# A change to a kernel

A Trainium2 kernel in Tile for eight cores. Each change is traced through the code before it is run; then its result is given, and at the end why.

## The kernel

This version passes the check below. Parts that the changes do not touch are left out, as marked.

~~~python
import contextlib
import math
import numpy as np
import concourse.bass as bass
import concourse.tile as tile
from concourse import mybir
from concourse.libnrt import PhysicalAddress
from concourse.kernels.custom_comms import subchip_allgather
from concourse.kernels.custom_comms.operand import DstId, remote_transfer
F32 = mybir.dt.float32
BF = mybir.dt.bfloat16
U8 = mybir.dt.uint8
# ... lines 13 to 17 left out
GROUPS = [list(range(8))]
N_ARMS = subchip_allgather.NODE * (1 if subchip_allgather.plan(4, 0) == subchip_allgather.plan(4, 1) else 4)
D = 1024
KT = 8
HD = 32
# ... lines 23 to 34 left out
def kernel(tc, ins, outs):
    nc = tc.nc
    out = outs[0]
    S, V, A, P, T = nc.sync, nc.vector, nc.scalar, nc.gpsimd, nc.tensor
    ident_np = np.eye(128, dtype=np.float32)
    tab = np.zeros((8, 128, 18), np.float32)
    for r in range(8):
        row = (r % 4) * 128 + np.arange(128)
        for R in range(8):
            tab[r, :, R] = float(R // 4 == r // 4)
            tab[r, :, 8 + R] = float(R == 4 * (r // 4))
        tab[r, :, 16] = (row < VL) / (VL * 1024.0)
# ... lines 47 to 54 stand in the diff
        ap_ = es.enter_context(tc.tile_pool(name="attn", bufs=3))
# ... lines 56 to 64 stand in the diff
                if len(flight) >= IN_FLIGHT:
                    tc.add_manual_dep(
                        d.ins, flight[-IN_FLIGHT].ins.name,
                        mybir.DependencyInfo(mybir.DependencyClass.Sync, mybir.DependencyReason.DATA),
# ... lines 69 to 76 stand in the diff
                    for k in range(0, 4, 2):
                        ld(t[:, 4 * n + k:4 * n + k + 2, :], v[:, n, k:k + 2])
            else:
                v = ap.rearrange("(k p) c -> p k c", p=128)
# ... lines 81 to 90 stand in the diff
        wTf = early[:, 7168:8192]
        wT = wTf.rearrange("p (k n) -> p k n", k=KT)
        q2u = early2[:, 0:4096].bitcast(U8).rearrange("p (k n) -> p k n", k=KT)
        wo_raw = early2[:, 4096:5120]
        kvo = early2[:, 5120:6144]
        q1b = early2[:, 6144:7168]
# ... lines 97 to 134 stand in the diff
        gwl = cp.tile([128, 6], BF, name="gwl")
        ld(gwl[:, 0:3], ins["L1_ffn_gate_w"][D:D + 1, :].to_broadcast([128, 3]), gate=False)
        ld(gwl[:, 3:6], ins["L1_ffn_gate_b"][None, :].to_broadcast([128, 3]), gate=False)
        b1r = cp.tile([24, 128], BF, name="b1r")
# ... lines 139 to 182 stand in the diff
            hT = xp.tile([128, KT, 128], BF, name="hT")
            pt = p1.tile([128, KT, 128], BF, name="pt", tag="b1")
            for n in range(2):
                for k in range(4):
                    T.transpose(pt[:, 4 * n + k, :], h[:, n * 512 + k:(n + 1) * 512:4], ident[:])
            if scale is None:
                V.tensor_copy(hT[:, 0:4, :], pt[:, 0:4, :])
                A.copy(hT[:, 4:8, :], pt[:, 4:8, :])
            else:
# ... lines 192 to 202 stand in the diff
        V.tensor_scalar(q1u[:], x_bf[:], qa[:, 0:1], qa[:, 1:2], ALU.mult, ALU.add)
        V.tensor_scalar(q1b[:], q1u[:], sc[:, 5:6], None, ALU.subtract)
        q1T = xp.tile([128, KT, 128], BF, name="hT")
# ... lines 206 to 260 stand in the diff
                T.matmul(ps_kv[:, g * 256:(g + 1) * 256], lhsT=wkv[:, 0, k, g * 128:(g + 1) * 128],
                         rhs=cT[:, k, :], start=k == 0, stop=k == KT - 1)
        for t in range(2):
# ... lines 264 to 270 stand in the diff
            for arm in tc.SwitchCoreId([mybir.EngineType.Pool], n=N_ARMS):
                me = subchip_allgather.plan(4, arm.node_id_4 & 1)[arm.pa.phys]
                cc.remote_dma_fused([
                    remote_transfer(
                        dst_ids=[DstId(rid=PhysicalAddress.from_phys(w.dst).rid, pnc=PhysicalAddress.from_phys(w.dst).pnc)],
                        dma_engine_mask=w.engines, remote_sem=cc.sems[0].sem, src=kvo, dst=kvs[:, me.rank, :])
# ... lines 277 to 315 stand in the diff
                for k in range(4):
                    for e in range(2):
                        T.matmul(pd[64 * e:64 * e + 64, j, :], lhsT=ldn[:, n, 2 * j + e, k, :], rhs=h1T[:, 4 * n + k, :],
                                 start=n + k == 0, stop=n + k == 4)
        pc = p1.tile([128, 64], F32, name="pc", tag="b1")
        T.matmul(pc[:], lhsT=ones_f[0:1, :], rhs=plall[0:1].rearrange("p r f -> p (r f)"), start=True, stop=True)
        lg = sp.tile([128, 8, 8], F32, name="lg")
        V.tensor_tensor(lg[:], pc[:].rearrange("p (r e) -> p e r", e=8), same_b[:, None, :].to_broadcast([128, 8, 8]), ALU.mult)
        ls = sp.tile([128, 8], F32, name="ls")
        V.reduce_sum(ls[:], lg[:], axis=AX.X)
        nmx = sp.tile([128, 1], F32, name="nmx")
        V.tensor_reduce(nmx[:], ls[:], AX.X, ALU.max, negate=True)
        ce = sp.tile([128, 8], F32, name="ce")
        cs = sp.tile([128, 1], F32, name="cs")
        A.activation(ce[:], ls[:], AF.Exp, bias=nmx[:], accum_out=cs[:])
        cr = sp.tile([128, 1], F32, name="cr")
        V.reciprocal(cr[:], cs[:])
        cf = sp.tile([128, 4], F32, name="cf")
        for hh in range(2):
            q = slice(64 * hh, 64 * hh + 64)
# ... lines 336 to 380 stand in the diff
                    ps = p2.tile([128, D], F32, name="psM", tag="b2")
                    for n in range(2):
                        T.matmul(ps[:, n * 512:(n + 1) * 512], lhsT=Q2[u][64 * i:64 * i + 64, j, :],
                                 rhs=K2[u][64 * i:64 * i + 64, n * 512:(n + 1) * 512], start=True, stop=True)
                    V.tensor_reduce(nms[u][:, j, i:i + 1], ps[:], AX.X, ALU.max, negate=True)
            else:
                pool, tag = (p2, "b2") if u == 0 and j % 2 else (pm, "m2")
                ps = pool.tile([128, 2, 512], F32, name="psM", tag=tag)
                for i in range(2):
                    T.matmul(ps[:, i, :], lhsT=Q2[u][64 * i:64 * i + 64, j, :],
                             rhs=K2[u][64 * i:64 * i + 64].rearrange("p (r c) -> p r c", r=4)[:, :, 0:128],
                             start=True, stop=True)
                V.tensor_reduce(nms[u][:, j, :], ps[:], AX.X, ALU.max, negate=True)
        def put_max(u, shift):
            V.tensor_scalar(m4z[u][:, :, 32:128:64], nms[u][:], shift, None, ALU.add)
            pt = p1.tile([128, 4, 128], F32, name="ptm", tag="b1")
            for j in range(4):
                T.matmul(pt[:, j, :], lhsT=m4z[u][:, j, :], rhs=ident[:], start=True, stop=True)
            V.tensor_tensor(Qm[u][:], pt[:], Q2[u][:], ALU.add)
        def attention(full, shift, ps_o):
            OT = xp.tile([128, KT, 128], BF, name="hT")
# ... lines 402 to 445 stand in the diff
        V.tensor_reduce(okr[:, 0:1], sums[:].rearrange("p u x -> p (u x)"), AX.X, ALU.min)
        V.tensor_reduce(okr[:, 1:2], sums[:].rearrange("p u x -> p (u x)"), AX.X, ALU.max)
        okf = sp.tile([128, 2], BF, name="okf")
        V.tensor_scalar(okf[:, 0:1], okr[:, 0:1], SUM_LO, None, ALU.is_ge)
        V.tensor_scalar(okf[:, 1:2], okr[:, 1:2], SUM_HI, None, ALU.is_le)
        pok = p1.tile([1, 2], F32, name="pok", tag="b1")
        T.matmul(pok[:], lhsT=ones_bf[:, 0:1], rhs=okf[:], start=True, stop=True)
        okt = sp.tile([1, 1], F32, name="okt")
        V.reduce_sum(okt[:], pok[:], axis=AX.X)
        oki = sp.tile([1, 1], I32, name="oki")
        V.tensor_copy(oki[:], okt[:])
# ... lines 457 to 498 stand in the diff
        gb = sp.tile([128, 5, 8], F32, name="gb")
        V.tensor_tensor(gb[:, 0:2], gv[:, 0:2], same_b[:, None, :].to_broadcast([128, 2, 8]), ALU.mult)
        V.tensor_tensor(gb[:, 2:5], gv[:, 2:5], first_b[:, None, :].to_broadcast([128, 3, 8]), ALU.mult)
        vts = sp.tile([128, 5], F32, name="vts")
        V.reduce_sum(vts[:], gb[:], axis=AX.X)
        rat = sp.tile([128, 1], F32, name="rat")
        V.tensor_scalar(rat[:], vts[:, 0:1], 1e-8, None, ALU.add)
        V.reciprocal(rat[:], rat[:])
        V.tensor_tensor(rat[:], rat[:], vts[:, 1:2], ALU.mult)
# ... lines 508 to 537 left out
        V.scalar_tensor_tensor(rk[:, 0:1], gt[:, 0:1], -1.0, gt[:, 1:2], ALU.mult, ALU.subtract)
        V.tensor_scalar(rk[:, 0:1], rk[:, 0:1], 2.0, None, ALU.add)
        V.scalar_tensor_tensor(rk[:, 1:2], gt[:, 0:1], 1.0, gt[:, 2:3], ALU.add, ALU.subtract)
        V.tensor_tensor(rk[:, 2:3], gt[:, 1:2], gt[:, 2:3], ALU.add)
        cgt = sp.tile([128, 2, 3], F32, name="cgt")
        V.tensor_scalar(cgt[:, 0, :], rk[:], 0.0, wv[:, 0:1], ALU.is_equal, ALU.mult)
        V.tensor_scalar(cgt[:, 1, :], rk[:], 1.0, wv[:, 1:2], ALU.is_equal, ALU.mult)
        cg = sp.tile([128, 3], F32, name="cg")
        V.tensor_tensor(cg[:], cgt[:, 0, :], cgt[:, 1, :], ALU.add)
# ... lines 547 to 561 stand in the diff
            s = slice(c * CH, (c + 1) * CH)
            pf = p2.tile([128, CH], F32, name="pf", tag="b2")
            T.matmul(pf[:], lhsT=identf[:], rhs=x3[:, s], start=True, stop=False)
            T.matmul(pf[:], lhsT=cTb[:], rhs=b2[:, s], start=False, stop=False)
            for e in range(3):
                for k in range(KT):
                    T.matmul(pf[:], lhsT=acts[e][:, k, :], rhs=w2[e][:, k, s], start=False, stop=e == 2 and k == KT - 1)
            V.tensor_copy(ofin[:, s], pf[:])
            with tc.collective(replica_groups=GROUPS, shared_outs=[oall[:, :, s]], sems=1, stream="o") as cc:
                inc = cc.remote_dma_broadcast_einops(oall[:, :, s], ofin[:, s], remote_sem=cc.sems[0], repeat="R p f -> S p R f")
                cc.wait_inc(cc.sems[0], inc, acquire=[oall[:, :, s]])
            S.dma_start(out=ov[:, :, s], in_=oall[:, :, s])
~~~

## The check

Each version is built for the chip and then run in the instruction-level simulator with its race detector on. The run must end, and the outputs must be finite and agree with the reference within bounds. A version can fail by a data race, a semaphore race, a deadlock, NaN or inf, wrong values, a read of memory that it has not written, or a refusal by the build. The simulator fills memory that was never written with NaN and refuses most reads of bytes that still belong to an earlier tile. Tile gives a tile its slot at its first write; tiles of one tag take their slots in the order in which the code first writes them, while other ready work may be reordered; a deadlock over slots is found when the kernel is built. The race detector takes semaphore waits and drains, with what follows from them, as order. Queue order serves between TensorE's matmuls and transposes, except in the row-tile case below; on another engine it does not order a compute instruction's write after an earlier compute instruction's read, whatever the distance. It also counts as data races, when nothing orders them, two engines on one PSUM bank and 32-partition quadrant, reads included; two matmuls from different row tiles of one tiling mode into one bank and quadrant; and two Pool instructions in which different Q7 cores both read or both write the same 16 partitions, the cores being counted from each operand's start partition. A wait on an engine's compute instruction covers its earlier compute instructions. Most reads of SBUF or PSUM bytes last written under another tensor's name are refused, padding included.

## Change 1, to the kernel above

~~~diff
--- before.py
+++ after.py
@@ -47,8 +47,8 @@
         tab[r, :, 17] = (row >= VL) / ((512 - VL) * 1024.0)
     ident_d = nc.inline_tensor(ident_np, name="ident_np")
     tab_d = nc.inline_tensor(tab.reshape(8 * 128, 18), name="tab_np")
+    ENG = mybir.EngineType
     with contextlib.ExitStack() as es:
-        wp = es.enter_context(tc.tile_pool(name="wp", bufs=8))
         cp = es.enter_context(tc.tile_pool(name="cp", bufs=1))
         xp = es.enter_context(tc.tile_pool(name="xp", bufs=2))
         sp = es.enter_context(tc.tile_pool(name="sp", bufs=2))
@@ -56,9 +56,11 @@
         p2 = es.enter_context(tc.tile_pool(name="p2", bufs=2, space=PSUM))
         pm = es.enter_context(tc.tile_pool(name="pm", bufs=1, space=PSUM))
         p1 = es.enter_context(tc.tile_pool(name="p1", bufs=2, space=PSUM))
-        pidg = nc.gpsimd.partition_id()
-        pidt = nc.tensor.partition_id()
+        es.enter_context(tc.manual_schedule(engines={ENG.PE, ENG.DVE, ENG.Activation, ENG.Pool, ENG.SP}))
         flight = []
+        slots = [cp.tile([128, KT * D], BF, name=f"slot{i}") for i in range(8)]
+        def wide(i):
+            return slots[i][:].rearrange("p (k n) -> p k n", k=KT)
         def ld(dst, src, gate=True):
             d = S.dma_start(out=dst, in_=src)
             if gate:
@@ -69,8 +71,8 @@
                         reason="bounded loads in flight")
                 flight.append(d)
             return d
-        def load_w(name, ap, interleaved):
-            t = wp.tile([128, KT, D], BF, name=name, tag="w")
+        def load_w(slot, ap, interleaved):
+            t = wide(slot)
             if interleaved:
                 v = ap.rearrange("(n p k) c -> p n k c", n=2, k=4)
                 for n in range(2):
@@ -81,10 +83,10 @@
                 for k in range(0, KT, 2):
                     ld(t[:, k:k + 2, :], v[:, k:k + 2])
             return t
-        early = wp.tile([128, 8 * D], BF, name="early", tag="w")
-        craw = wp.tile([128, KT, D], BF, name="craw", tag="w")
-        q2 = wp.tile([128, KT, D], BF, name="q2", tag="w")
-        early2 = wp.tile([128, 8 * D], BF, name="early2", tag="w")
+        early = slots[0]
+        craw = wide(1)
+        q2 = wide(2)
+        early2 = slots[3]
         wkv = early[:, 0:4096].rearrange("p (a k n) -> p a k n", a=2, k=KT)
         cT = early[:, 4096:6144].rearrange("p (k n) -> p k n", k=KT)
         lwq = early[:, 6144:7168]
@@ -97,38 +99,40 @@
         q1u = early2[:, 7168:7680].bitcast(U8)
         sc_bf = cp.tile([128, 8], BF, name="sc_bf")
         x_bf = cp.tile([128, D], BF, name="x_bf")
+        def ld_scale(eng, i, nm):
+            eng.dma_start(out=sc_bf[:, 4 + i:5 + i], in_=ins[nm][None, :].to_broadcast([128, 1]))
         ld(x_bf[:], ins["x"][0])
-        for i, nm in enumerate(("L0_xattn_x1_scale", "L0_xattn_x1_zp", "L0_xattn_x2_scale", "L0_xattn_x2_zp")):
-            (A, P)[i // 2].dma_start(out=sc_bf[:, 4 + i:5 + i], in_=ins[nm][None, :].to_broadcast([128, 1]))
+        ld_scale(A, 2, "L0_xattn_x2_scale")
+        ld_scale(A, 3, "L0_xattn_x2_zp")
+        ld_scale(A, 0, "L0_xattn_x1_scale")
+        ld_scale(S, 1, "L0_xattn_x1_zp")
+        ident = cp.tile([128, 128], BF, name="ident")
+        P.dma_start(out=ident[:], in_=ident_d[:, :])
         cv = ins["ctx_4096"][0].rearrange("(k p) n -> p k n", p=128)
         for k in range(KT):
             ld(craw[:, k, :], cv[:, k])
-        ident = cp.tile([128, 128], BF, name="ident")
-        P.dma_start(out=ident[:], in_=ident_d[:, :])
+            if k == 5:
+                for i, nm in enumerate(("g_xattn", "g_ffn")):
+                    ld(sc_bf[:, 2 * i:2 * i + 2], ins[nm][None, :].to_broadcast([128, 2]), gate=False)
         ld(wo_raw[:], ins["L0_ffn_W_org"][:, :])
         for a, nm in enumerate(("L1_xattn_Wk", "L1_xattn_Wv")):
             for k in range(0, KT, 4):
                 ld(wkv[:, a, k:k + 4], ins[nm].rearrange("(k p) n -> p k n", p=128)[:, k:k + 4])
-        for i, nm in enumerate(("g_xattn", "g_ffn")):
-            ld(sc_bf[:, 2 * i:2 * i + 2], ins[nm][None, :].to_broadcast([128, 2]), gate=False)
-        tabs = cp.tile([128, 18], F32, name="tabs")
-        P.dma_start(out=tabs[:], in_=tab_d[bass.ds(pidg * 128, 128), :])
-        same_b, first_b, vtm = tabs[:, 0:8], tabs[:, 8:16], tabs[:, 16:18]
         lkeys = cp.tile([8, 128], BF, name="lkeys")
         ld(lkeys[:], ins["L0_ffn_lora_keys"][:, :], gate=False)
         ld(lwq[:], ins["L0_ffn_Wq"][:, :])
-        wTall = wp.tile([128, 8, KT * 128], BF, name="wTall", tag="w")
-        lora = wp.tile([128, 2, KT, 512], BF, name="lora", tag="w")
-        ldv = ins["L0_ffn_lora_down"].rearrange("e (n p k) r -> p n e k r", n=2, k=4)
-        lupv = ins["L0_ffn_lora_up"].rearrange("e r n -> (e r) n").rearrange("(j p) n -> p j n", p=128)
-        lup = lora[:, 1].rearrange("p k n -> p (k n)").rearrange("p (j n) -> p j n", j=4)
+        wTall = slots[4][:].rearrange("p (r f) -> p r f", r=8)
+        lora = slots[5][:].rearrange("p (a k n) -> p a k n", a=2, k=KT)
+        ldv = ins["L0_ffn_lora_down"].rearrange("e (n p k) r -> p n e (k r)", n=2, k=4)
         ldn = lora[:, 0].rearrange("p k n -> p (k n)").rearrange("p (n e k r) -> p n e k r", n=2, e=8, k=4)
         for n in range(2):
             for e in range(0, 8, 4):
-                ld(ldn[:, n, e:e + 4].rearrange("p e k r -> p e (k r)"), ldv[:, n, e:e + 4].rearrange("p e k r -> p e (k r)"))
-        for j in range(0, 4, 1):
+                ld(ldn[:, n, e:e + 4].rearrange("p e k r -> p e (k r)"), ldv[:, n, e:e + 4])
+        lupv = ins["L0_ffn_lora_up"].rearrange("e r n -> (e r) n").rearrange("(j p) n -> p j n", p=128)
+        lup = lora[:, 1].rearrange("p k n -> p (k n)").rearrange("p (j n) -> p j n", j=4)
+        for j in range(4):
             ld(lup[:, j], lupv[:, j])
-        wq = load_w("wq", ins["L1_xattn_Wq"], True)
+        wq = load_w(6, ins["L1_xattn_Wq"], True)
         gw_bf = cp.tile([128, KT, 3], BF, name="gw_bf")
         ld(gw_bf[:].rearrange("p (n k) c -> p n (k c)", n=2),
            ins["L1_ffn_gate_w"][0:D, :].rearrange("(n p k) c -> p n (k c)", n=2, k=4), gate=False)
@@ -139,44 +143,62 @@
         ld(b1r[:], ins["L1_ffn_b1"].rearrange("e (k p) -> (e k) p", p=128), gate=False)
         b2 = cp.tile([3, D], BF, name="b2")
         ld(b2[:], ins["L1_ffn_b2"][:, :], gate=False)
+        wqp = wide(7)
+        K2 = [cp.tile([128, D], BF, name=f"K2_{u}") for u in range(4)]
+        V2 = cp.tile([128, KT, 8, HD + 1], BF, name="V2")
+        m4z = [cp.tile([128, 4, 128], BF, name=f"m4z{u}") for u in range(4)]
+        Q2 = [cp.tile([128, 4, 128], BF, name=f"Q2_{u}") for u in range(4)]
+        Qm = [cp.tile([128, 4, 128], BF, name=f"Qm_{u}") for u in range(4)]
+        ones_bf = cp.tile([128, 128], BF, name="ones_bf")
+        ones_f = cp.tile([128, 128], F32, name="ones_f")
         nhalf = cp.tile([128, 1], F32, name="nhalf")
+        pay = cp.tile([8, 2, 8], F32, name="pay")
+        junk = cp.tile([128, D], BF, name="junk")
+        V.memset(m4z[0][:], 0.0)
+        V.memset(ones_bf[:], 1.0)
         V.memset(nhalf[:], -0.5)
-        ones_bf = cp.tile([128, 128], BF, name="ones_bf")
-        V.memset(ones_bf[:], 1.0)
-        ones_f = cp.tile([128, 128], F32, name="ones_f")
+        V.memset(pay[:], 0.0)
         V.memset(ones_f[:], 1.0)
-        pay = cp.tile([8, 2, 8], F32, name="pay")
-        V.memset(pay[:], 0.0)
-        sc = cp.tile([128, 8], F32, name="sc")
-        V.tensor_copy(sc[:, 4:8], sc_bf[:, 4:8])
-        rs = cp.tile([128, 2], F32, name="rs")
-        V.reciprocal(rs[:, 0:2], sc[:, 4:8:2])
+        for u in range(1, 4):
+            V.memset(m4z[u][:], 0.0)
+        for u in range(2):
+            for i in range(2):
+                V.memset(Q2[u][64 * i + 32:64 * i + 64], 0.0)
+        A.activation(junk[:, 0:1], ones_f[:, 0:1], AF.Exp)
+        warm = pm.tile([128, 512], F32, name="warm", tag="m2")
+        for _ in range(14):
+            T.matmul(warm[:], lhsT=ones_bf[:], rhs=m4z[0][:].rearrange("p j q -> p (j q)"), start=True, stop=True)
         identf = cp.tile([128, 128], F32, name="identf")
-        def gemm(ps, hT, w, first=True, last=True):
-            for n in range(2):
-                for k in range(KT):
-                    T.matmul(ps[:, n * 512:(n + 1) * 512], lhsT=hT[:, k, :], rhs=w(k, n),
-                             start=first and k == 0, stop=last and k == KT - 1)
-        def stats(src):
-            st = sp.tile([128, 2, 6], F32, name="st")
-            for i in range(2):
-                V.bn_stats(st[:, i, :], src[:, i * 512:(i + 1) * 512])
+        tabs = cp.tile([128, 18], F32, name="tabs")
+        same_b, first_b, vtm = tabs[:, 0:8], tabs[:, 8:16], tabs[:, 16:18]
+        def bn(src, st, i):
+            V.bn_stats(st[:, i, :], src[:, i * 512:(i + 1) * 512])
+        def stats_end(st):
             mv = sp.tile([128, 2], F32, name="mv")
             V.bn_aggr(mv[:], st[:])
             ve = sp.tile([128, 1], F32, name="ve")
             V.tensor_scalar(ve[:], mv[:, 1:2], 1e-5, None, ALU.add)
             rstd = sp.tile([128, 1], F32, name="rstd")
             P.tensor_tensor(rstd[:], ve[:], nhalf[:], ALU.pow)
+            return mv, rstd
+        def neg_mean(mv, rstd):
             nmr = sp.tile([128, 1], F32, name="nmr")
             V.tensor_scalar(nmr[:], mv[:, 0:1], rstd[:], -1.0, ALU.mult, ALU.mult)
-            return mv, rstd, nmr
-        def layer_norm(ps, name):
+            return nmr
+        def normalise(src, mv, rstd, nmr):
+            h = xp.tile([128, D], BF, name="h")
+            V.tensor_scalar(h[:, 0:512], src[:, 0:512], mv[:, 0:1], rstd[:], ALU.subtract, ALU.mult)
+            A.activation(h[:, 512:D], src[:, 512:D], AF.Identity, scale=rstd[:], bias=nmr[:])
+            return h
+        def layer_norm(ps, mid=None):
             xt = xp.tile([128, D], F32, name="xres")
+            st = sp.tile([128, 2, 6], F32, name="st")
             A.copy(xt[:, 0:512], ps[:, 0:512])
-            mv, rstd, nmr = stats(ps)
-            h = xp.tile([128, D], BF, name="h")
-            V.tensor_scalar(h[:, 0:512], ps[:, 0:512], mv[:, 0:1], rstd[:], ALU.subtract, ALU.mult)
-            A.activation(h[:, 512:D], ps[:, 512:D], AF.Identity, scale=rstd[:], bias=nmr[:])
+            bn(ps, st, 0)
+            bn(ps, st, 1)
+            mv, rstd = stats_end(st)
+            nmr = neg_mean(mv, rstd)
+            h = normalise(ps, mv, rstd, nmr)
             A.copy(xt[:, 512:D], ps[:, 512:D])
             return xt, h, rstd, nmr
         def transpose_h(h, scale=None):
@@ -192,11 +214,30 @@
                 V.tensor_scalar(hT[:, 0:4, :], pt[:, 0:4, :], scale, None, ALU.mult)
                 A.activation(hT[:, 4:8, :], pt[:, 4:8, :], AF.Copy, scale=scale)
             return hT
-        def residual(ps, xt, stop=False):
+        def residual(ps, xt):
             for n in range(2):
                 s = slice(n * 512, (n + 1) * 512)
-                T.matmul(ps[:, s], lhsT=identf[:], rhs=xt[:, s], start=True, stop=stop)
-        _, rstd, nmr = stats(x_bf)
+                T.matmul(ps[:, s], lhsT=identf[:], rhs=xt[:, s], start=True, stop=False)
+        st = sp.tile([128, 2, 6], F32, name="st")
+        bn(x_bf, st, 0)
+        bn(x_bf, st, 1)
+        sc = cp.tile([128, 8], F32, name="sc")
+        rs = cp.tile([128, 2], F32, name="rs")
+        V.tensor_copy(sc[:, 6:8], sc_bf[:, 6:8])
+        V.reciprocal(rs[:, 1:2], sc[:, 6:7])
+        def quant(k, eng):
+            if eng is A:
+                A.activation(q2u[:, k, :], craw[:, k, :], AF.Identity, scale=rs[:, 1:2], bias=sc[:, 7:8])
+            else:
+                P.tensor_scalar(q2u[:, k, :], craw[:, k, :], rs[:, 1:2], sc[:, 7:8], ALU.mult, ALU.add)
+        def center(k):
+            V.tensor_scalar(q2[:, k, :], q2u[:, k, :], sc[:, 7:8], None, ALU.subtract)
+        mv, rstd = stats_end(st)
+        quant(0, A)
+        quant(1, P)
+        V.tensor_copy(sc[:, 4:6], sc_bf[:, 4:6])
+        V.reciprocal(rs[:, 0:1], sc[:, 4:5])
+        nmr = neg_mean(mv, rstd)
         qa = sp.tile([128, 2], F32, name="qa")
         V.tensor_scalar(qa[:, 0:1], rstd[:], rs[:, 0:1], None, ALU.mult)
         V.tensor_scalar(qa[:, 1:2], nmr[:], rs[:, 0:1], sc[:, 5:6], ALU.mult, ALU.add)
@@ -206,55 +247,69 @@
         pt = p1.tile([128, KT, 128], BF, name="pt", tag="b1")
         for k in range(KT):
             T.transpose(pt[:, k, :], q1b[:, k * 128:(k + 1) * 128], ident[:])
+        quant(2, A)
+        quant(3, P)
+        center(0)
         V.tensor_copy(q1T[:, 0:4, :], pt[:, 0:4, :])
         A.copy(q1T[:, 4:8, :], pt[:, 4:8, :])
-        for k in range(KT):
-            if k % 2 == 0:
-                A.activation(q2u[:, k, :], craw[:, k, :], AF.Identity, scale=rs[:, 1:2], bias=sc[:, 7:8])
-            else:
-                P.tensor_scalar(q2u[:, k, :], craw[:, k, :], rs[:, 1:2], sc[:, 7:8], ALU.mult, ALU.add)
-            V.tensor_scalar(q2[:, k, :], q2u[:, k, :], sc[:, 7:8], None, ALU.subtract)
+        center(1)
+        quant(4, A)
+        quant(5, P)
+        center(2)
+        center(3)
+        quant(6, A)
+        quant(7, P)
+        P.dma_start(out=identf[:], in_=ident_d[:, :])
+        pidg = nc.gpsimd.partition_id()
+        P.dma_start(out=tabs[:], in_=tab_d[bass.ds(pidg * 128, 128), :])
+        pidt = nc.tensor.partition_id()
+        kk = (pidt % 4) * 2
+        ps_a = p2.tile([128, D], F32, name="ps_a", tag="b2")
+        def g1(k):
+            for n in range(2):
+                T.matmul(ps_a[:, n * 512:(n + 1) * 512], lhsT=q1T[:, k, :], rhs=q2[:, k, n * 512:(n + 1) * 512],
+                         start=k == 0, stop=k == KT - 1)
+        center(4)
+        for k in range(5):
+            g1(k)
+        pt = p1.tile([128, KT, 128], BF, name="pt", tag="b1")
+        for n in range(2):
+            for k in range(4):
+                T.transpose(pt[:, 4 * n + k, :], wo_raw[:, n * 512 + k:(n + 1) * 512:4], ident[:])
+        A.copy(wT[:], pt[:])
+        center(5)
+        center(6)
+        center(7)
+        g1(5)
+        g1(6)
+        cts = []
+        for t in range(2):
+            pt = p1.tile([128, KT, 128], BF, name="pt", tag="b1")
+            for k in range(KT):
+                T.transpose(pt[:, k, :], craw[:, bass.ds(kk + t, 1), k * 128:(k + 1) * 128].rearrange("p a n -> p (a n)"), ident[:])
+            A.copy(cT[:, :, t * 128:(t + 1) * 128], pt[:])
+            if t == 0:
+                g1(7)
         V.tensor_copy(sc[:, 0:4], sc_bf[:, 0:4])
         tg = cp.tile([128, 4], F32, name="tg")
         A.activation(tg[:], sc[:, 0:4], AF.Tanh)
         c1 = cp.tile([128, 1], F32, name="c1")
         V.tensor_scalar(c1[:], tg[:, 0:1], sc[:, 4:5], sc[:, 6:7], ALU.mult, ALU.mult)
-        V.tensor_copy(identf[:], ident[:])
-        ps_a = p2.tile([128, D], F32, name="ps_a", tag="b2")
-        for k in range(KT):
-            for n in range(2):
-                T.matmul(ps_a[:, n * 512:(n + 1) * 512], lhsT=q1T[:, k, :], rhs=q2[:, k, n * 512:(n + 1) * 512],
-                         start=k == 0, stop=k == KT - 1)
         x1 = xp.tile([128, D], F32, name="xres")
+        st = sp.tile([128, 2, 6], F32, name="st")
         for n in range(2):
             s = slice(n * 512, (n + 1) * 512)
             V.scalar_tensor_tensor(x1[:, s], ps_a[:, s], c1[:], x_bf[:, s], ALU.mult, ALU.add)
-        K2 = [cp.tile([128, D], BF, name=f"K2_{u}") for u in range(4)]
-        V2 = cp.tile([128, KT, 8, HD + 1], BF, name="V2")
-        m4z = [cp.tile([128, 4, 128], BF, name=f"m4z{u}") for u in range(4)]
-        Q2 = [cp.tile([128, 4, 128], BF, name=f"Q2_{u}") for u in range(4)]
-        Qm = [cp.tile([128, 4, 128], BF, name=f"Qm_{u}") for u in range(4)]
-        for u in range(4):
+        bn(x1, st, 0)
+        bn(x1, st, 1)
+        with tc.collective(replica_groups=GROUPS, shared_outs=[wTall], sems=1, stream="w") as cc:
+            inc = cc.remote_dma_broadcast_einops(wTall, wTf, remote_sem=cc.sems[0], repeat="R p f -> S p R f")
+            cc.wait_inc(cc.sems[0], inc, acquire=[wTall])
+        wTv = wTall.rearrange("p r (k o) -> p r k o", k=KT)
+        for u in range(3):
             for i in range(2):
                 P.memset(K2[u][64 * i + 32:64 * i + 64, :], 1.0)
-                P.memset(Q2[u][64 * i + 32:64 * i + 64], 0.0)
-            P.memset(m4z[u][:], 0.0)
-        P.memset(V2[:, :, :, HD:HD + 1], 1.0)
-        pt = p1.tile([128, KT, 128], BF, name="pt", tag="b1")
-        for n in range(2):
-            for k in range(4):
-                T.transpose(pt[:, 4 * n + k, :], wo_raw[:, n * 512 + k:(n + 1) * 512:4], ident[:])
-        A.copy(wT[:], pt[:])
-        with tc.collective(replica_groups=GROUPS, shared_outs=[wTall[:]], sems=1, stream="w") as cc:
-            inc = cc.remote_dma_broadcast_einops(wTall[:], wTf, remote_sem=cc.sems[0], repeat="R p f -> S p R f")
-            cc.wait_inc(cc.sems[0], inc, acquire=[wTall[:]])
-        wTv = wTall[:].rearrange("p r (k o) -> p r k o", k=KT)
-        kk = (pidt % 4) * 2
-        for t in range(2):
-            pt = p1.tile([128, KT, 128], BF, name="pt", tag="b1")
-            for k in range(KT):
-                T.transpose(pt[:, k, :], craw[:, bass.ds(kk + t, 1), k * 128:(k + 1) * 128].rearrange("p a n -> p (a n)"), ident[:])
-            A.copy(cT[:, :, t * 128:(t + 1) * 128], pt[:])
+        mv, rstd = stats_end(st)
         ps_kv = pm.tile([128, 1024], F32, name="ps_kv", tag="m2")
         for g in range(2):
             for k in range(KT):
@@ -264,7 +319,37 @@
             for k in range(KT):
                 T.matmul(ps_kv[:, 512 + t * 256:512 + (t + 1) * 256], lhsT=cT[:, k, t * 128:(t + 1) * 128],
                          rhs=wkv[:, 1, k, :], start=k == 0, stop=k == KT - 1)
+        nmr = neg_mean(mv, rstd)
+        h1 = normalise(x1, mv, rstd, nmr)
+        h1T = transpose_h(h1, tg[:, 2:3])
         A.copy(kvo[:], ps_kv[:])
+        pk = p1.tile([128, 8], BF, name="pk", tag="b1")
+        T.transpose(pk[:], lkeys[:], ident[0:8, 0:8])
+        kT = cp.tile([128, 8], BF, name="kT")
+        V.tensor_copy(kT[:], pk[:])
+        phs = p1.tile([128, KT], F32, name="phs", tag="b1")
+        for n in range(2):
+            for k in range(4):
+                T.matmul(phs[:, 4 * n + k:4 * n + k + 1], lhsT=h1[:, n * 512 + k:(n + 1) * 512:4], rhs=ones_bf[:, 0:1],
+                         start=True, stop=True)
+        hs = sp.tile([128, KT], F32, name="hs")
+        V.tensor_copy(hs[:], phs[:])
+        pg = p1.tile([128, KT, 8], F32, name="pg", tag="b1")
+        for n in range(2):
+            for k in range(4):
+                T.matmul(pg[:, 4 * n + k, :], lhsT=lwq[:, n * 512 + k:(n + 1) * 512:4], rhs=kT[:], start=True, stop=True)
+        Gm = cp.tile([128, KT, 8], F32, name="Gm")
+        V.tensor_scalar(Gm[:], pg[:], 1.0 / (512.0 * math.sqrt(128.0)), None, ALU.mult)
+        ps_b = p2.tile([128, D], F32, name="ps_b", tag="b2")
+        residual(ps_b, x1)
+        pl = p1.tile([1, 8], F32, name="pl", tag="b1")
+        for k in range(KT):
+            T.matmul(pl[:], lhsT=hs[:, k:k + 1], rhs=Gm[:, k, :], start=k == 0, stop=k == KT - 1)
+        V.tensor_copy(pay[0:1, 0, :], pl[:])
+        plall = cp.tile([8, 8, 8], F32, name="plall")
+        with tc.collective(replica_groups=GROUPS, shared_outs=[plall[:]], sems=1, stream="s") as cc:
+            inc = cc.remote_dma_broadcast_einops(plall[:], pay[:, 0, :], remote_sem=cc.sems[0], repeat="R p f -> S p R f")
+            cc.wait_inc(cc.sems[0], inc, acquire=[plall[:]])
         kvs = cp.tile([128, 4, 1024], BF, name="kvs")
         with tc.collective(replica_groups=GROUPS, shared_outs=[kvs[:]], sems=2, stream="kv") as cc:
             passed = cc.remote_sem_update_broadcast(cc.sems[1]).ins
@@ -277,39 +362,16 @@
                     for w in me.writes])
             cc.wait_inc(cc.sems[0], 16, acquire=[kvs[:]])
             cc.wait_inc(cc.sems[1], passed.remote_sem_inc(), acquire=[kvs[:]])
-        pk = p1.tile([128, 8], BF, name="pk", tag="b1")
-        T.transpose(pk[:], lkeys[:], ident[0:8, 0:8])
-        kT = cp.tile([128, 8], BF, name="kT")
-        V.tensor_copy(kT[:], pk[:])
-        pg = p1.tile([128, KT, 8], F32, name="pg", tag="b1")
+        for i in range(2):
+            P.memset(K2[3][64 * i + 32:64 * i + 64, :], 1.0)
+        P.memset(V2[:, :, :, HD:HD + 1], 1.0)
+        for u in range(2, 4):
+            for i in range(2):
+                P.memset(Q2[u][64 * i + 32:64 * i + 64], 0.0)
         for n in range(2):
-            for k in range(4):
-                T.matmul(pg[:, 4 * n + k, :], lhsT=lwq[:, n * 512 + k:(n + 1) * 512:4], rhs=kT[:], start=True, stop=True)
-        Gm = cp.tile([128, KT, 8], F32, name="Gm")
-        V.tensor_scalar(Gm[:], pg[:], 1.0 / (512.0 * math.sqrt(128.0)), None, ALU.mult)
-        mv, rstd, nmr = stats(x1)
-        h1 = xp.tile([128, D], BF, name="h")
-        V.tensor_scalar(h1[:, 0:512], x1[:, 0:512], mv[:, 0:1], rstd[:], ALU.subtract, ALU.mult)
-        A.activation(h1[:, 512:D], x1[:, 512:D], AF.Identity, scale=rstd[:], bias=nmr[:])
-        h1T = transpose_h(h1, tg[:, 2:3])
-        phs = p1.tile([128, KT], F32, name="phs", tag="b1")
-        for n in range(2):
-            for k in range(4):
-                T.matmul(phs[:, 4 * n + k:4 * n + k + 1], lhsT=h1[:, n * 512 + k:(n + 1) * 512:4], rhs=ones_bf[:, 0:1],
-                         start=True, stop=True)
-        hs = sp.tile([128, KT], F32, name="hs")
-        V.tensor_copy(hs[:], phs[:])
-        pl = p1.tile([1, 8], F32, name="pl", tag="b1")
-        for k in range(KT):
-            T.matmul(pl[:], lhsT=hs[:, k:k + 1], rhs=Gm[:, k, :], start=k == 0, stop=k == KT - 1)
-        V.tensor_copy(pay[0:1, 0, :], pl[:])
-        plall = cp.tile([8, 8, 8], F32, name="plall")
-        with tc.collective(replica_groups=GROUPS, shared_outs=[plall[:]], sems=1, stream="s") as cc:
-            inc = cc.remote_dma_broadcast_einops(plall[:], pay[:, 0, :], remote_sem=cc.sems[0], repeat="R p f -> S p R f")
-            cc.wait_inc(cc.sems[0], inc, acquire=[plall[:]])
-        ps_b = p2.tile([128, D], F32, name="ps_b", tag="b2")
-        residual(ps_b, x1)
-        gemm(ps_b, h1T, lambda k, n: wTv[:, 4 * n:4 * n + 4, k, :], first=False, last=False)
+            for k in range(KT):
+                T.matmul(ps_b[:, n * 512:(n + 1) * 512], lhsT=h1T[:, k, :], rhs=wTv[:, 4 * n:4 * n + 4, k, :],
+                         start=False, stop=False)
         pd = p1.tile([128, 4, 128], F32, name="pd", tag="b1")
         for j in range(4):
             for n in range(2):
@@ -336,45 +398,50 @@
             V.tensor_scalar(cf[q, :], ce[q, hh:8:2], cr[q, :], None, ALU.mult)
         hlT = cp.tile([128, 4, 128], BF, name="hlT")
         for j in range(4):
-            V.tensor_scalar(hlT[:, j, :], pd[:, j, :], cf[:, j:j + 1], None, ALU.mult)
+            if j % 2:
+                A.activation(hlT[:, j, :], pd[:, j, :], AF.Copy, scale=cf[:, j:j + 1])
+            else:
+                V.tensor_scalar(hlT[:, j, :], pd[:, j, :], cf[:, j:j + 1], None, ALU.mult)
         for n in range(2):
             for j in range(4):
                 T.matmul(ps_b[:, n * 512:(n + 1) * 512], lhsT=hlT[:, j, :], rhs=lup[:, j, n * 512:(n + 1) * 512],
                          start=False, stop=j == 3)
-        wqp = wp.tile([128, KT, D], BF, name="wqp", tag="w")
-        for k in range(KT):
-            for g in range(2):
-                (V if (k + g) % 2 else P).tensor_copy(
+        wo = load_w(0, ins["L1_xattn_Wo"], False)
+        w1 = [load_w(1 + e, ins["L1_ffn_w1"][e], True) for e in range(3)]
+        w2 = [load_w(4 + e, ins["L1_ffn_w2"][e], False) for e in range(2)]
+        def put_k(u, cpy):
+            g, a = u // 2, u % 2
+            for i in range(2):
+                cpy(K2[u][64 * i:64 * i + HD, :].rearrange("p (r c) -> p r c", r=4),
+                    kvs[64 * i + 32 * a:64 * i + 32 * a + HD, :, g * 256:(g + 1) * 256])
+        def put_v(r4, cpy):
+            cpy(V2[:, 2 * r4:2 * r4 + 2].rearrange("p t v c -> p (t v) c")[:, :, 0:HD],
+                kvs[:, r4, 512:1024].rearrange("p (x d) -> p x d", d=HD))
+        x2, h2, _, _ = layer_norm(ps_b)
+        put_k(0, P.tensor_copy)
+        for r4 in range(4):
+            put_v(r4, P.tensor_copy)
+        for u in range(1, 4):
+            put_k(u, P.tensor_copy)
+        h2T = transpose_h(h2)
+        for g in range(2):
+            for k in range(KT):
+                V.tensor_copy(
                     wqp[:, k, g * 512:(g + 1) * 512].rearrange("p (j l d) -> p j l d", j=4, l=4),
                     wq[:, k, g * 512:(g + 1) * 512].rearrange("p (l j d) -> p j l d", j=4, l=4),
                 )
-        for g in range(2):
-            for a in range(2):
-                for i in range(2):
-                    P.tensor_copy(
-                        K2[2 * g + a][64 * i:64 * i + HD, :].rearrange("p (r c) -> p r c", r=4),
-                        kvs[64 * i + 32 * a:64 * i + 32 * a + HD, :, g * 256:(g + 1) * 256])
-        for r4 in range(4):
-            P.tensor_copy(
-                V2[:, 2 * r4:2 * r4 + 2].rearrange("p t v c -> p (t v) c")[:, :, 0:HD],
-                kvs[:, r4, 512:1024].rearrange("p (x d) -> p x d", d=HD))
-        wo = load_w("wo", ins["L1_xattn_Wo"], False)
-        w1 = [load_w(f"w1_{e}", ins["L1_ffn_w1"][e], True) for e in range(3)]
-        w2 = [load_w(f"w2_{e}", ins["L1_ffn_w2"][e], False) for e in range(3)]
-        x2, h2, _, _ = layer_norm(ps_b, "h2")
-        h2T = transpose_h(h2)
-        for g in range(2):
             pq = p1.tile([128, 4, 128], F32, name="pq", tag="b1")
-            for j in range(4):
-                for k in range(KT):
+            for k in range(KT):
+                for j in range(4):
                     T.matmul(pq[:, j, :], lhsT=wqp[:, k, g * 512 + j * 128:g * 512 + (j + 1) * 128], rhs=h2T[:, k, :],
-                             start=k == 0, stop=k == KT - 1)
+                             start=k + j == 0, stop=k + j == KT + 2)
             for i in range(2):
                 A.activation(Q2[2 * g][64 * i:64 * i + 32], pq[64 * i:64 * i + 32], AF.Copy, scale=HD ** -0.5)
-                V.tensor_scalar(Q2[2 * g + 1][64 * i:64 * i + 32], pq[64 * i + 32:64 * i + 64], HD ** -0.5, None, ALU.mult)
+            for i in range(2):
+                A.activation(Q2[2 * g + 1][64 * i:64 * i + 32], pq[64 * i + 32:64 * i + 64], AF.Copy, scale=HD ** -0.5)
+        w2.append(load_w(6, ins["L1_ffn_w2"][2], False))
         nms = [cp.tile([128, 4, 2], F32, name=f"nm{u}") for u in range(4)]
         sums = cp.tile([128, 4, 8], F32, name="sums")
-        x3s = []
         def row_max(u, j, full):
             if full:
                 for i in range(2):
@@ -402,44 +469,66 @@
             for j in range(4):
                 row_max(0, j, full)
             put_max(0, shift)
-            for u in range(4):
-                g, a = u // 2, u % 2
-                po = p1.tile([128, 8, HD + 1], F32, name="po", tag="b1")
-                pts = [None] * KT
-                def pv(kt):
-                    for i in range(2):
-                        for j in range(4):
-                            T.matmul(po[:, 4 * i + j, :], lhsT=pts[kt][:, i, j * 128:(j + 1) * 128],
-                                     rhs=V2[:, kt, 4 * g + a + 2 * i, :], start=kt + i + j == 0, stop=kt + i + j == KT + 3)
-                for kt in range(KT):
-                    ps = p2.tile([128, 2, 512], F32, name="psS", tag="b2")
-                    for i in range(2):
-                        T.matmul(ps[:, i, :], lhsT=K2[u][64 * i:64 * i + 64, kt * 128:(kt + 1) * 128],
-                                 rhs=Qm[u][64 * i:64 * i + 64].rearrange("p j q -> p (j q)"), start=True, stop=True)
-                    pts[kt] = ap_.tile([128, 2, 512], BF, name="PT")
-                    A.activation(pts[kt][:], ps[:], AF.Exp)
-                    if kt > 0:
-                        pv(kt - 1)
-                    if u < 3 and kt in (0, 1, 3, 5):
-                        row_max(u + 1, (0, 1, 3, 5).index(kt), full)
-                    if u < 3 and kt == 6:
-                        put_max(u + 1, shift)
-                    if u == 3 and kt == 2:
-                        if ps_o is None:
-                            ps_o = pm.tile([128, D], F32, name="ps_o", tag="m2")
-                        residual(ps_o, x2)
-                pv(KT - 1)
-                V.tensor_copy(sums[:, u, :], po[:, :, HD])
+            pts, po, Ous = {}, {}, {}
+            korder = (0, 1, 2, 3, 4, 6, 5, 7)
+            def wo_part(ks):
+                for n in range(2):
+                    for k in ks:
+                        T.matmul(ps_o[:, n * 512:(n + 1) * 512], lhsT=OT[:, k, :], rhs=wo[:, k, n * 512:(n + 1) * 512],
+                                 start=False, stop=k == 7)
+            def scores(u, kt):
+                ps = p2.tile([128, 2, 512], F32, name="psS", tag="b2")
+                for i in range(2):
+                    T.matmul(ps[:, i, :], lhsT=K2[u][64 * i:64 * i + 64, kt * 128:(kt + 1) * 128],
+                             rhs=Qm[u][64 * i:64 * i + 64].rearrange("p j q -> p (j q)"), start=True, stop=True)
+                pts[u, kt] = ap_.tile([128, 2, 512], BF, name="PT")
+                A.activation(pts[u, kt][:], ps[:], AF.Exp)
+            def pv(u, kt):
+                if kt == 0:
+                    po[u] = p1.tile([128, 8, HD + 1], F32, name="po", tag="b1")
+                for i in range(2):
+                    for j in range(4):
+                        T.matmul(po[u][:, 4 * i + j, :], lhsT=pts[u, kt][:, i, j * 128:(j + 1) * 128],
+                                 rhs=V2[:, kt, 4 * (u // 2) + u % 2 + 2 * i, :], start=kt + i + j == 0,
+                                 stop=kt + i + j == KT + 3)
+            def divide(u):
+                V.tensor_copy(sums[:, u, :], po[u][:, :, HD])
                 rc = sp.tile([128, 8], F32, name="rc")
                 V.reciprocal(rc[:], sums[:, u, :])
                 V.tensor_scalar(rc[:], rc[:], tg[:, 1:2], None, ALU.mult)
-                Ou = ap_.tile([128, 8, HD], BF, name="Ou")
-                V.tensor_tensor(Ou[:], po[:, :, 0:HD], rc[:, :, None].to_broadcast([128, 8, HD]), ALU.mult)
+                Ous[u] = ap_.tile([128, 8, HD], BF, name="Ou")
+                V.tensor_tensor(Ous[u][:], po[u][:, :, 0:HD], rc[:, :, None].to_broadcast([128, 8, HD]), ALU.mult)
+            def put_o(u):
                 pto = p1.tile([128, 2, 128], BF, name="pto", tag="b1")
                 for i in range(2):
-                    T.transpose(pto[:, i, :], Ou[:, 4 * i:4 * i + 4, :].rearrange("p j d -> p (j d)"), ident[:])
-                V.tensor_copy(OT[:, 4 * g + a:4 * g + a + 3:2, :], pto[:])
-            gemm(ps_o, OT, lambda k, n: wo[:, k, n * 512:(n + 1) * 512], first=False)
+                    T.transpose(pto[:, i, :], Ous[u][:, 4 * i:4 * i + 4, :].rearrange("p j d -> p (j d)"), ident[:])
+                k0 = 4 * (u // 2) + u % 2
+                V.tensor_copy(OT[:, k0:k0 + 3:2, :], pto[:])
+            seq = [(u, kt) for u in range(4) for kt in range(KT)]
+            for ix, (u, kt) in enumerate(seq):
+                scores(u, kt)
+                if kt == 1 and u > 0:
+                    put_o(u - 1)
+                if ix > 0:
+                    pv(*seq[ix - 1])
+                    if kt == 0:
+                        divide(u - 1)
+                if u < 3 and kt in (1, 2, 4, 5):
+                    row_max(u + 1, (1, 2, 4, 5).index(kt), full)
+                if u < 3 and kt == 7:
+                    put_max(u + 1, shift)
+                if u == 3 and kt == 2:
+                    if ps_o is None:
+                        ps_o = pm.tile([128, D], F32, name="ps_o", tag="m2")
+                    residual(ps_o, x2)
+                if u == 3 and kt == 4:
+                    wo_part(korder[0:3])
+                if u == 3 and kt == 6:
+                    wo_part(korder[3:6])
+            pv(3, KT - 1)
+            divide(3)
+            put_o(3)
+            wo_part(korder[6:8])
             return ps_o
         ps_o = attention(False, -SHIFT, None)
         okr = sp.tile([128, 2], F32, name="okr")
@@ -457,42 +546,42 @@
         n_ok = nc.values_load(oki[:], min_val=0, max_val=256)
         with tc.If(n_ok < 256):
             attention(True, 0.0, ps_o)
-        x3, h3, rstd, nmr = layer_norm(ps_o, "h3")
+        x3, h3, rstd, nmr = layer_norm(ps_o)
         h3T = transpose_h(h3)
+        rsum = sp.tile([128, 1], F32, name="rsum")
+        A.activation(junk[:], x3[:], AF.Abs, scale=rstd[:], bias=nmr[:], accum_out=rsum[:])
         pgl = p1.tile([128, 4], F32, name="pgl", tag="b1")
         for k in range(KT):
             T.matmul(pgl[:, 0:3], lhsT=h3T[:, k, :], rhs=gw_bf[:, k, :], start=k == 0, stop=k == KT - 1)
-        junk = cp.tile([128, D], BF, name="junk")
-        rsum = sp.tile([128, 1], F32, name="rsum")
-        A.activation(junk[:], x3[:], AF.Abs, scale=rstd[:], bias=nmr[:], accum_out=rsum[:])
         gwlf = cp.tile([128, 6], F32, name="gwlf")
         V.tensor_copy(gwlf[:], gwl[:])
         glg = sp.tile([128, 3], F32, name="glg")
         V.tensor_tensor(glg[:], pgl[:, 0:3], gwlf[:, 3:6], ALU.add)
         V.tensor_copy(pay[0:1, 1, 2:5], glg[0:1, :])
-        pst = p1.tile([1, 2], F32, name="pst", tag="b1")
-        T.matmul(pst[:], lhsT=rsum[:], rhs=vtm, start=True, stop=True)
-        V.tensor_copy(pay[0:1, 1, 0:2], pst[:])
-        gall = cp.tile([8, 8, 8], F32, name="gall")
-        with tc.collective(replica_groups=GROUPS, shared_outs=[gall[:]], sems=1, stream="s") as cc:
-            inc = cc.remote_dma_broadcast_einops(gall[:], pay[:, 1, :], remote_sem=cc.sems[0], repeat="R p f -> S p R f")
-            cc.wait_inc(cc.sems[0], inc, acquire=[gall[:]])
         b1f = cp.tile([128, 24], F32, name="b1f")
         pb = p1.tile([128, 24], BF, name="pb", tag="b1")
         T.transpose(pb[:], b1r[:], ident[0:24, 0:24])
         V.tensor_copy(b1f[:], pb[:])
-        acts = []
-        for e, fn in ((0, AF.Tanh), (1, AF.Gelu), (2, AF.Silu)):
-            aT = cp.tile([128, KT, 128], BF, name=f"aT{e}")
-            for fh in range(2):
-                pp = p1.tile([128, 4, 128], F32, name="pp", tag="b1")
-                for f4 in range(4):
-                    f = 4 * fh + f4
-                    for k in range(KT):
-                        T.matmul(pp[:, f4, :], lhsT=w1[e][:, k, f * 128:(f + 1) * 128], rhs=h3T[:, k, :],
-                                 start=k == 0, stop=k == KT - 1)
-                    A.activation(aT[:, f, :], pp[:, f4, :], fn, bias=b1f[:, 8 * e + f:8 * e + f + 1])
-            acts.append(aT)
+        gall = cp.tile([8, 8, 8], F32, name="gall")
+        acts = [cp.tile([128, KT, 128], BF, name=f"aT{e}") for e in range(3)]
+        fns = (AF.Tanh, AF.Gelu, AF.Silu)
+        def up(e, fh):
+            pp = p1.tile([128, 4, 128], F32, name="pp", tag="b1")
+            for f4 in range(4):
+                f = 4 * fh + f4
+                for k in range(KT):
+                    T.matmul(pp[:, f4, :], lhsT=w1[e][:, k, f * 128:(f + 1) * 128], rhs=h3T[:, k, :],
+                             start=k == 0, stop=k == KT - 1)
+                A.activation(acts[e][:, f, :], pp[:, f4, :], fns[e], bias=b1f[:, 8 * e + f:8 * e + f + 1])
+        up(0, 0)
+        pst = pm.tile([1, 2], F32, name="pst", tag="m2")
+        T.matmul(pst[:], lhsT=rsum[:], rhs=vtm, start=True, stop=True)
+        V.tensor_copy(pay[0:1, 1, 0:2], pst[:])
+        with tc.collective(replica_groups=GROUPS, shared_outs=[gall[:]], sems=1, stream="s") as cc:
+            inc = cc.remote_dma_broadcast_einops(gall[:], pay[:, 1, :], remote_sem=cc.sems[0], repeat="R p f -> S p R f")
+            cc.wait_inc(cc.sems[0], inc, acquire=[gall[:]])
+        up(0, 1)
+        up(1, 0)
         pgb = pm.tile([128, 512], F32, name="pgb", tag="m2")
         T.matmul(pgb[:, 0:64], lhsT=ones_f[0:1, :], rhs=gall[0:1].rearrange("p r f -> p (r f)"), start=True, stop=True)
         gv = pgb[:, 0:64].rearrange("p (r f) -> p f r", f=8)
@@ -547,15 +636,23 @@
         dg = cp.tile([128, 3, 128], F32, name="dg")
         for e in range(3):
             V.tensor_scalar(dg[:, e, :], identf[:], cg[:, e:e + 1], None, ALU.mult)
+        up(1, 1)
         crep = pm.tile([128, 3, 128], F32, name="crep", tag="m2")
         T.matmul(crep[:], lhsT=ones_f[:], rhs=dg[:], start=True, stop=True)
         pcT = p1.tile([3, 128], F32, name="pcT", tag="b1")
         T.transpose(pcT[:], cg[:], identf[:])
         cTb = cp.tile([3, 128], BF, name="cTb")
         V.tensor_copy(cTb[:], pcT[:])
-        for e in range(3):
-            V.tensor_tensor(acts[e][:], acts[e][:], crep[:, e, None, :].to_broadcast([128, KT, 128]), ALU.mult)
-        oall = wp.tile([128, 8, D], BF, name="oall", tag="w")
+        def scale_act(e):
+            for fh in range(2):
+                q = slice(4 * fh, 4 * fh + 4)
+                V.tensor_tensor(acts[e][:, q], acts[e][:, q], crep[:, e, None, :].to_broadcast([128, 4, 128]), ALU.mult)
+        scale_act(0)
+        scale_act(1)
+        up(2, 0)
+        up(2, 1)
+        scale_act(2)
+        oall = wide(7)
         ofin = cp.tile([128, D], BF, name="ofin")
         ov = out.rearrange("b (r p) n -> p (b r) n", p=128)
         for c in range(D // CH):
~~~

### Trace

1. The diff, in order.
 - Pools: `wp` (eight 16 KiB slots) goes. `slots[0..7]` in `cp` replace it, and `tc.manual_schedule` on five engines fixes the written order.
 - Loads: `load_w` takes a slot number. early=0, craw=1, q2=2, early2=3, wTall=4, lora=5, wq=6, wqp=7; later wo=0, w1=1..3, w2=4..6, oall=7.
 - Scales: `ld_scale` fills `sc_bf` columns 4..7; `sc` and `rs` are filled piecewise.
 - Preamble: memsets move to V, and `warm` (tag m2) and a one-column Exp into `junk` are new.
 - `stats` is split; quantise, centre and `g1` are interleaved; `identf` comes by DMA.
 - Collectives run w, s, kv. `phs`, `pg`, `pl` and `residual(ps_b, x1)` move earlier.
 - `hlT` is split between A and V; `wqp` is all V; the `pq` loops are swapped; `Q2` is written by A.
 - Attention is pipelined across u, with `wo_part` in pieces.
 - Tail: `up(e, fh)`, `scale_act`, and `pst` moved to tag m2.

2. Slot contents under one name. Can a reader meet bytes of another tensor? All users of slot 3 are views of one tensor: `q2u` at 0:4096, `wo_raw` 4096:5120, `kvo` 5120:6144, `q1b` 6144:7168, `q1u` 7168:7680. They are disjoint. A second user such as `load_w(3, ...)` writes all 8192 columns before `up(2, 0)` reads. `wTall` is written by all eight ranks, 8 × 1024 columns, before `wTv` is read. No stale name remains. Space is unchanged for these: 8 × 16 KiB in both.

3. Overwrites that tile release used to guard. `wo = load_w(0, ...)` overwrites `wkv`, `cT`, `lwq` and `wTf`; all their readers precede it in the text, and Tile tracks write-after-read on a tile. Slots 1 to 3 follow `craw`'s dynamic transposes, `g1(7)` and the kv collective's send of `kvo`. Slot 4 follows the `wTv` matmuls, slot 5 the `lup` matmuls, and slot 6, written by `w2.append(load_w(6, ...))`, comes after both g passes over `wq`. `oall = wide(7)` is written by peers; `wqp` is last read by `pq`, an access of the same tile ahead of the collective. How the collective's readiness is signalled is not printed; nothing printed bypasses it.

4. Scales. i=2,3,0,1 go to columns 6,7,4,5, the old positions. `rs[:, 1:2]` reads `sc[:, 6:7]` after the copy of 6:8; `rs[:, 0:1]` reads column 4 after the copy of 4:6; `qa` needs column 5, also copied. `sc[:, 0:4]` is copied before `tg`. x2's scales move from Pool to A, where a cast would be refused by the hardware DGE, per the Trainium skill's "DMA: Bandwidth & Descriptors". The input dtypes are not printed; x1's pair already went through A into the same bf16 tile, and the names form one family. The fp32 `ident_d` into bf16 `ident` stays on Pool; into F32 `identf` there is no cast.

5. Does written order create a wait cycle at the start? V: memsets, bn, `rs`, bn_aggr, `ve`; P: pow, quant(1); V: `nmr`, `qa`, `q1b`; PE transposes; A: quant(0), quant(2), then the `q1T` copy. `center(k)` needs quant(k), always written earlier. `g1(0..4)` follows `center(4)`, and g1(5), g1(6) and g1(7) follow `center(7)`. Every wait points upward in the text.

6. Tag b1, two slots. The `pt` tiles, `pk`, `phs` and `pg` are each copied out before the second tile after them. `pl` is copied to `pay`, then `pd` lives across `pc`: two live tiles, and `hlT` frees `pd` before h2's `pt`. In attention the order is ptm0, po0, ptm1, pto0, po1. When ptm1 is first written (u=0, kt=7) only po0 is live. At u=1, kt=0 `pv(0, 7)` and `divide(0)` finish po0; at kt=1 `put_o(0)` makes pto0, then `pv(1, 0)` makes po1. At most two live tiles, and each release is upstream.

7. Tag m2, one slot: warm, ps_kv, the row_max tiles with `full` false (except u=0 with odd j), ps_o, pst, pgb, crep. `row_max` ends at u=2, kt=5; ps_o starts at u=3, kt=2. `pst` follows layer_norm's reads of ps_o and is copied before pgb. `crep` follows the omitted lines that may use pgb, as it did before. `warm` is never read; its inputs `ones_bf` and `m4z[0]` are memset first.

8. `pq` with k outside j: does start clear a neighbour's sum? `start=k + j == 0` holds only for k=0, j=0. That clears the whole 2 KiB bank; j=1..3 at k=0 find clear bits and overwrite, and k=1..7 add. This is the idiom that the Trainium skill's "PSUM — Partial Sum Buffer" gives for groups on disjoint columns. Stop falls at 7+3 = 10 = KT+2.

9. `wo_part`. put_o(0) writes OT 0,2; put_o(1) 1,3; put_o(2) 4,6; put_o(3) 5,7. At u=3, kt=4 columns 0,1,2 are read; at kt=6 columns 3,4,6; at the end 5,7. All are written before they are read. `residual` at kt=2 starts both banks, and k=7 ends each. In the closure `ps_o` is bound at kt=2, before the first call.

10. PV buffers. `PT` has three slots: scores(u,kt) writes one while pv reads the previous. At (1,0), `pts[0,7]` is read after scores(1,0). At the last trip pv(3,7) follows the loop. Row tiles i=0 and i=1 of `scores` write different banks, and slot reuse waits for the Exp.

11. PSUM sharing. `hlT` now has A and V reading the bank of `pd`. Would that collide? It would if unordered, but Tile's bank tracking serialises a same-bank pair of engines within a tensor. The `Q2[2 * g + 1]` activations read pq at partition 32 or 96 and write at 0 or 64, both legal quadrant starts; V no longer reads pq, so only A does.

12. Pool cores. `put_k(1)` reads kvs partitions 32..63 with cores 0 and 1, while `put_v` reads them with cores 2 and 3. The K columns are 0:512 and the V columns 512:1024, so no byte is shared. Memset rows 32:64 and put_k rows 0:32 of K2 are disjoint. If the rule counts any bytes of those partitions, the order is not visible in the text; this stays a small doubt.

13. Collectives. Pool order is w, memsets, pow, s, kv. `s` needs `pl` from `hs` and `Gm`; `hs` depends on the pow written before it, and neither takes data from kv or w. Every core runs the same order, so no cross-core cycle appears. `gall` needs both halves of `pay`: columns 2:5 from `glg` and 0:2 from `pst`, both earlier. `oall` chunks follow `ofin`.

14. Tail. `up(2, ·)` precedes `scale_act(2)`; `scale_act(0)` follows `up(0, 1)` and `scale_act(1)` follows `up(1, 1)`. All `acts` are scaled before the `pf` matmuls. `pcT`, `pp` and `pb` are each drained promptly. The Exp into `junk` is overwritten by the Abs activation and never read.

15. Weighing. No certain fault was met. The riskiest new access is the reuse of one tensor for two lives, above all `oall` on slot 7 written by peers; `pq`, the last reader of `wqp`, stands well before the collective on the same tracked tile. Leftover doubt lies in unprinted builder behaviour with `manual_schedule` and in the Pool cores. The forecast is a pass.

Verdict before the run: it passes the check (chance of passing: 75 in 100).

### Result

The version passed the check.

## Why change 1 passed

A near version deadlocked:

~~~text
concourse.bass_interp.DeadlockException: Deadlock detected!
Tile w1_2_191 (needed by I-192, InstDMACopy from kernel.py::63) is waiting for a slot of tag 'w' of pool 'wp' (bufs=8); all of that tag's slots are held by craw_121, early2_123, early_120, lora_152, w1_0_181, w1_1_186, wo_176, wq_161.
If the tiles on a line above must be live at the same time, raise bufs= for their tag or give some of them another tag.
Core 0, ins I-193, InstDMACopy from kernel.py::63 deadlocked waiting for instruction I-192, InstDMACopy from kernel.py::63 to start in instruction I-193
[cut]
~~~

From that version to this one (the hunks that bear on the fault; 3 others are left out):

~~~diff
--- before.py
+++ after.py
@@ -50,5 +50,4 @@
     ENG = mybir.EngineType
     with contextlib.ExitStack() as es:
-        wp = es.enter_context(tc.tile_pool(name="wp", bufs=8))
         cp = es.enter_context(tc.tile_pool(name="cp", bufs=1))
         xp = es.enter_context(tc.tile_pool(name="xp", bufs=2))
@@ -60,4 +59,7 @@
         es.enter_context(tc.manual_schedule(engines={ENG.PE, ENG.DVE, ENG.Activation, ENG.Pool, ENG.SP}))
         flight = []
+        slots = [cp.tile([128, KT * D], BF, name=f"slot{i}") for i in range(8)]
+        def wide(i):
+            return slots[i][:].rearrange("p (k n) -> p k n", k=KT)
         def ld(dst, src, gate=True):
             d = S.dma_start(out=dst, in_=src)
@@ -70,6 +72,6 @@
                 flight.append(d)
             return d
-        def load_w(name, ap, interleaved):
-            t = wp.tile([128, KT, D], BF, name=name, tag="w")
+        def load_w(slot, ap, interleaved):
+            t = wide(slot)
             if interleaved:
                 v = ap.rearrange("(n p k) c -> p n k c", n=2, k=4)
@@ -82,8 +84,8 @@
                     ld(t[:, k:k + 2, :], v[:, k:k + 2])
             return t
-        early = wp.tile([128, 8 * D], BF, name="early", tag="w")
-        craw = wp.tile([128, KT, D], BF, name="craw", tag="w")
-        q2 = wp.tile([128, KT, D], BF, name="q2", tag="w")
-        early2 = wp.tile([128, 8 * D], BF, name="early2", tag="w")
+        early = slots[0]
+        craw = wide(1)
+        q2 = wide(2)
+        early2 = slots[3]
         wkv = early[:, 0:4096].rearrange("p (a k n) -> p a k n", a=2, k=KT)
         cT = early[:, 4096:6144].rearrange("p (k n) -> p k n", k=KT)
@@ -120,6 +122,6 @@
         ld(lkeys[:], ins["L0_ffn_lora_keys"][:, :], gate=False)
         ld(lwq[:], ins["L0_ffn_Wq"][:, :])
-        wTall = wp.tile([128, 8, KT * 128], BF, name="wTall", tag="w")
-        lora = wp.tile([128, 2, KT, 512], BF, name="lora", tag="w")
+        wTall = slots[4][:].rearrange("p (r f) -> p r f", r=8)
+        lora = slots[5][:].rearrange("p (a k n) -> p a k n", a=2, k=KT)
         ldv = ins["L0_ffn_lora_down"].rearrange("e (n p k) r -> p n e (k r)", n=2, k=4)
         ldn = lora[:, 0].rearrange("p k n -> p (k n)").rearrange("p (n e k r) -> p n e k r", n=2, e=8, k=4)
@@ -131,5 +133,5 @@
         for j in range(4):
             ld(lup[:, j], lupv[:, j])
-        wq = load_w("wq", ins["L1_xattn_Wq"], True)
+        wq = load_w(6, ins["L1_xattn_Wq"], True)
         gw_bf = cp.tile([128, KT, 3], BF, name="gw_bf")
         ld(gw_bf[:].rearrange("p (n k) c -> p n (k c)", n=2),
@@ -142,8 +144,5 @@
         b2 = cp.tile([3, D], BF, name="b2")
         ld(b2[:], ins["L1_ffn_b2"][:, :], gate=False)
-        wqp = wp.tile([128, KT, D], BF, name="wqp", tag="w")
-        wo = load_w("wo", ins["L1_xattn_Wo"], False)
-        w1 = [load_w(f"w1_{e}", ins["L1_ffn_w1"][e], True) for e in range(3)]
-        w2 = [load_w(f"w2_{e}", ins["L1_ffn_w2"][e], False) for e in range(3)]
+        wqp = wide(7)
         K2 = [cp.tile([128, D], BF, name=f"K2_{u}") for u in range(4)]
         V2 = cp.tile([128, KT, 8, HD + 1], BF, name="V2")
@@ -408,4 +407,7 @@
                 T.matmul(ps_b[:, n * 512:(n + 1) * 512], lhsT=hlT[:, j, :], rhs=lup[:, j, n * 512:(n + 1) * 512],
                          start=False, stop=j == 3)
+        wo = load_w(0, ins["L1_xattn_Wo"], False)
+        w1 = [load_w(1 + e, ins["L1_ffn_w1"][e], True) for e in range(3)]
+        w2 = [load_w(4 + e, ins["L1_ffn_w2"][e], False) for e in range(2)]
         def put_k(u, cpy):
             g, a = u // 2, u % 2
@@ -438,4 +440,5 @@
             for i in range(2):
                 A.activation(Q2[2 * g + 1][64 * i:64 * i + 32], pq[64 * i + 32:64 * i + 64], AF.Copy, scale=HD ** -0.5)
+        w2.append(load_w(6, ins["L1_ffn_w2"][2], False))
         nms = [cp.tile([128, 4, 2], F32, name=f"nm{u}") for u in range(4)]
         sums = cp.tile([128, 4, 8], F32, name="sums")
~~~

The easiest place to break was the lifetime of the eight weight buffers once the engines, SP among them, keep their written order. In the near version the calls `w1 = [load_w(f"w1_{e}", ...)]` and those for `w2` stood right after `b2`'s load, ahead of the `wTall` collective, the `lora` readers and `layer_norm`. The message says `w1_2` waits for a slot of tag 'w' while `craw`, `early2`, `early`, `lora`, `w1_0`, `w1_1`, `wo` and `wq` hold all eight.

`q2`, `wTall` and `wqp` are not among the holders, since all three are first written later than the loads. `craw`, `early`, `early2`, `lora` and `wq` still had uses written further down, and here a blocked load at that point closes a cycle with them through the order of first writes within the tag. Tiles of one tag are first written in code order, so `q2`, written by `center(0)`, must queue behind `w1_2`; `g1` needs `q2`, and the last readers of `craw` stand behind `g1` on TensorE. The printed part of the message names the holders, not this path.

Here `slots = [cp.tile(...) for i in range(8)]` with bufs=1 gives eight separately named tiles, so none of the eight waits for a release. A later life is a rewrite of the same tile. `wo = load_w(0, ...)`, `w1` and the first two `w2` come after the last `lup` matmul, and `w2.append(load_w(6, ...))` after the `pq` loop has read `wqp`, itself copied from `wq`. Of the readers, each rewrite thus waits only for those written earlier.

The trace in hindsight. Steps 2 and 3 decided it: fixed slots, with each reload after its last reader.

Step 10 holds: "row tiles i=0 and i=1 of `scores` write different banks" is right, and so is "at (1,0), `pts[0,7]` is read after scores(1,0)". Step 6's "the `pt` tiles, `pk`, `phs` and `pg` are each copied out" recounts right, and step 8's 7+3 = 10 = KT+2 is right.

Step 4 rested on unprinted input dtypes, step 7 on omitted lines that may use `pgb`, and step 3 on unprinted readiness signalling. The pass settles, for the check, the `manual_schedule` doubt and step 12's Pool-core doubt; neither is thereby settled for a chip. The trace did not name SP's load order against slot release as the deadlock risk.

To carry over. When a schedule is pinned to written order and weight buffers are reused, check for every reload that all readers of the buffer's earlier contents are written before it, and that no tile allocation must wait for a release written after it.
